# A change to a kernel

A Trainium2 kernel in raw Bass. Each change is traced through the code before it is run; then its result is given, and at the end why.

## The inputs

From the reference program:

~~~python
kernel_name = 'mk_cond_resid_d2_seqx_r4_1a945f'
~~~

The reference program's inputs, by name, type and shape:

~~~text
x: float32 [32, 256, 256]
itok_B_0_3: int32 [32]
itok_B_0_2: int32 [32]
L0_cond_lora_A: float32 [4, 16, 256]
L0_cond_lora_B: float32 [4, 256, 16]
L0_cond_lang_embed: float32 [4, 256]
L1_cond_W1: float32 [256, 64]
L1_cond_b1: float32 [64]
L1_cond_v: float32 [64]
~~~

## The kernel

This version passes the check below. Lines that stand in the diff are not repeated here, as marked.

~~~python
import concourse.bass as bass
from concourse import mybir
from contextlib import ExitStack
def lora_prompt_pool_kernel(
    nc: bass.Bass,
    x: bass.AP,
    prompt_type: bass.AP,
    language: bass.AP,
    lora_A: bass.AP,
    lora_B: bass.AP,
    lang_embed: bass.AP,
    W1: bass.AP,
    b1: bass.AP,
    v: bass.AP,
    out: bass.AP,
):
    fp32 = mybir.dt.float32
    bf16 = mybir.dt.bfloat16
    f32r = mybir.dt.float32r
    i32 = mybir.dt.int32
    ALU = mybir.AluOpType
    ACT = mybir.ActivationFunctionType
    B, S, D = x.shape
    L, R, _ = lora_A.shape
    A = W1.shape[1]
    P = 128
    NS = S // P
    ND = D // P
    NT = 3
    U = 8
    STEPS = B // U
    V = 4
    T0 = A
    REP = 3
    TL = T0 + (REP - 1) * R
    M = T0 + REP * R
    K = M + 2
    DZ = D + 2
    NEG = -1e30
    LOWEST = -3e38
    LOG2E = 1.4426950408889634
    ROUND = 12582912.0
    LN2_HI = 0.693359375
    LN2_LO = -2.12194440e-4
    LN2 = 0.6931471805599453
    NUDGE = 6e-5
    x_v = x.rearrange("b (c p) d -> b p c d", p=P)
    out_v = out.rearrange("b (c p) d -> b p c d", p=P)
    ctx = ExitStack()
    with ctx:
        def sb(name, shape, dt=fp32):
            return ctx.enter_context(nc.sbuf_tensor(name, shape, dt))
        def sem(name):
            return ctx.enter_context(nc.semaphore(name))
        x_in = sb("x_in", [P, U, NS, D])
        x1 = sb("x1", [P, B, NS, DZ])
        xT = sb("xT", [P, 2, ND, S])
        tanh = sb("tanh", [A, V, S])
        tT = sb("tT", [P, V, S], f32r)
        q = sb("q", [P, V, NS, S], f32r)
        y = sb("y", [P, V, NS, DZ])
        yh = sb("yh", [P, V, NS, DZ], f32r)
        yl = sb("yl", [P, V, NS, DZ], f32r)
        o = sb("o", [P, V, NS, D])
        wall = sb("wall", [P, L, ND, M])
        wallB = sb("wallB", [P, L, D])
        wsel = sb("wsel", [P, V, ND, M])
        wselB = sb("wselB", [P, V, D], f32r)
        mask = sb("mask", [P, NT, NS, S], bf16)
        pick = sb("pick", [P, B, P], bf16)
        picked = sb("picked", [P, B])
# ... lines 72 to 89 stand in the diff
        ids = sb("ids", [P, 2, B])
        lang_hot = sb("lang_hot", [L, B])
        part = sb("part", [P, 1])
        low = sb("low", [P, 1])
        sign = sb("sign", [P, 1])
        cnt_t = sb("cnt_t", [P, NT, NS])
        cnt = sb("cnt", [P, B, NS])
        hot = sb("hot", [P, NT, B])
        type_i = sb("type_i", [B, 1], i32)
        type_r = sb("type_r", [B, 1])
        hot_r = sb("hot_r", [B, NT])
        s_col = sb("s_col", [P, NS, B])
        n_col = sb("n_col", [P, NS, B])
        f_col = sb("f_col", [P, NS, B])
        g_col = sb("g_col", [P, NS, B])
        q_bias = sb("q_bias", [P, NS, B])
        n_row = sb("n_row", [B, S])
        pre = sb("pre", [B, S + 1])
        suf = sb("suf", [B, S + 1])
        m = sb("m", [B, 2, S])
# ... lines 110 to 123 stand in the diff
        consts = sem("consts")
        early_dve = sem("early_dve")
        link_d = sem("link_d")
        small_T = sem("small_T")
        G_ready = sem("G_ready")
        folded = sem("folded")
        lBx_ready = sem("lBx_ready")
        B_T = sem("B_T")
        wall_ready = sem("wall_ready")
        hB_ready = sem("hB_ready")
        wallB_ready = sem("wallB_ready")
        bias_L = sem("bias_L")
        bias_ready = sem("bias_ready")
        x_loaded = [sem(f"x_loaded{u}") for u in range(U)]
# ... lines 138 to 143 stand in the diff
        t_ready = sem("t_ready")
        lora_done = sem("lora_done")
        scored = sem("scored")
        x1_ready = sem("x1_ready")
        s_col_ready = sem("s_col_ready")
        s_row_done = sem("s_row_done")
        f_ready = sem("f_ready")
        g_ready = sem("g_ready")
        max_ready = sem("max_ready")
        arg_ready = sem("arg_ready")
        q_ready = sem("q_ready")
        y_ready = sem("y_ready")
        yh_ready = sem("yh_ready")
        yl_ready = sem("yl_ready")
# ... lines 158 to 164 stand in the diff
        def exists(i, u, ahead):
            return not isinstance(i, int) or 0 <= i * U + u + ahead < B
        def reused(i, u, slots):
            return not isinstance(i, int) or i * U + u >= slots
        def over(eng, body):
            for u in range(U):
                body(0, u)
            with eng.Fori(1, STEPS - 1) as i:
                for u in range(U):
                    body(i, u)
            for u in range(U):
                body(STEPS - 1, u)
# ... lines 177 to 183 stand in the diff
            def load(i, u):
                b = i * U + u
                if reused(i, u, U):
                    sp.wait_ge(x1_ready, b - U + 1)
                sp.dma_start(x_in[:, u, :, :], x_v[bass.ds(b, 1), :, :, :].rearrange("b p c d -> (b p) c d")
                             ).then_inc(x_loaded[u], 16)
            over(sp, load)
            def store(i, u):
                b = i * U + u
                sp.wait_ge(o_ready, b + 1)
                sp.dma_start(out_v[bass.ds(b, 1), :, :, :].rearrange("b p c d -> (b p) c d"), o[:, u % V, :, :]
                             ).then_inc(stored[u % V], 16)
            over(sp, store)
            for k in range(V):
                sp.wait_ge(stored[k], 16 * (B // V))
        @block.gpsimd
        def _(pool):
            nc.gpsimd.memset(ones[:], 1.0).then_inc(consts, 1)
            pool.wait_ge(consts, 1)
# ... lines 203 to 225 stand in the diff
                    nc.gpsimd.iota(cnt_t[:, t, c:c + 1], pattern=[[0, 1]], base=base, channel_multiplier=step,
                                   allow_small_or_imprecise_dtypes=True)
            for c in range(NS):
                for t, compare, base, step in ((0, ALU.is_ge, -c * P, 1), (1, ALU.is_ge, c * P, -1),
                                               (2, ALU.not_equal, c * P, -1)):
                    nc.gpsimd.affine_select(out=mask[:, t, c, :], in_=mask[:, t, c, :], compare_op=compare, fill=NEG,
                                            base=base, pattern=[[step, S]], channel_multiplier=-step)
            nc.gpsimd.memset(x1[:, :, :, D:DZ], 1.0).then_inc(consts, 1)
            def select(i, u):
# ... lines 235 to 248 stand in the diff
                pool.wait_ge(yh_ready, b + 1)
                if reused(i, u, V):
                    pool.wait_ge(pooled, b - V + 1)
                nc.gpsimd.tensor_tensor(yl[:, u % V, :, :], y[:, u % V, :, :], yh[:, u % V, :, :].bitcast(fp32), ALU.subtract
                                        ).then_inc(yl_ready, 1)
# ... lines 254 to 291 stand in the diff
                if reused(i, u, 2):
                    pe.wait_ge(xT_ready, b - 1)
                for c in range(ND):
                    for s in range(NS):
                        last = nc.tensor.transpose(xT_ps[u % 2][:, c * S + s * P:c * S + (s + 1) * P],
                                                   x_in[:, u, s, c * P:(c + 1) * P], ident[:])
                last.then_inc(transposed, 1)
            def project(i, u):
                b = i * U + u
                pe.wait_ge(xT_ready, b + 1)
                pe.wait_ge(w_selected, b + 1)
                if reused(i, u, 2):
                    pe.wait_ge(tanh_ready, b - 1)
                    pe.wait_ge(t_ready, b - 1)
                for c in range(ND):
                    last = nc.tensor.matmul(proj_ps[u % 2][0:M, 0:S], wsel[:, u % V, c, :],
                                            xT[:, u % 2, c, :], start=(c == 0), stop=(c == ND - 1))
                last.then_inc(projected, 1)
# ... lines 310 to 315 stand in the diff
                    last = nc.tensor.matmul(lora_ps[u % 2][:, s * D:(s + 1) * D], tT[T0:K, u % V, s * P:(s + 1) * P],
                                            wselB[T0:K, u % V, :], start=True, stop=True)
                last.then_inc(lora_done, 1)
                pe.wait_ge(tanh_ready, b + 1)
                for s in range(NS):
# ... lines 321 to 327 stand in the diff
                project(i, u)
                if exists(i, u, -2):
                    finish(*at(i, u, -2))
            over(pe, step)
            finish(STEPS - 1, U - 2)
            finish(STEPS - 1, U - 1)
            pe.wait_ge(s_col_ready, 1)
            for s in range(NS):
                last = nc.tensor.transpose(work_ps[0:B, s * P:(s + 1) * P], s_col[:, s, :], ident[:])
            last.then_inc(s_row_done, 1)
            pe.wait_ge(max_ready, 1)
            def argument(i, u):
                b = i * U + u
                kind = pe.value_load(ids_i[0:1, 1, bass.ds(b, 1)], min_val=0, max_val=NT - 1)
                if reused(i, u, 2):
                    pe.wait_ge(q_ready, b - 1)
                nc.tensor.matmul(arg_ps[u % 2][:, :], identb[:],
                                 mask[:, bass.ds(kind, 1), :, :].rearrange("p a c n -> p (a c n)"),
                                 start=True, stop=False)
                for s in range(NS):
                    last = nc.tensor.matmul(arg_ps[u % 2][:, s * S:(s + 1) * S],
                                            pick[:, bass.ds(b, 1), :].rearrange("p a n -> p (a n)"),
                                            parts[:], start=False, stop=(s == NS - 1))
                last.then_inc(arg_ready, 1)
            def pool_rows(i, u):
                b = i * U + u
                pe.wait_ge(q_ready, b + 1)
                pe.wait_ge(yl_ready, b + 1)
                if reused(i, u, 2):
                    pe.wait_ge(o_ready, b - 1)
# ... lines 358 to 364 stand in the diff
            def row_step(i, u):
                if exists(i, u, 1):
                    argument(*at(i, u, 1))
                pool_rows(i, u)
            over(pe, row_step)
# ... lines 370 to 388 stand in the diff
            last.then_inc(hB_ready, 1)
# ... lines 390 to 401 stand in the diff
                if reused(i, u, V):
                    act.wait_ge(scored, b - V + 1)
# ... lines 404 to 410 stand in the diff
                narrow(i, u)
            over(act, step)
            act.wait_ge(f_ready, 1)
# ... lines 414 to 420 stand in the diff
            def powers(i, u):
                b = i * U + u
                act.wait_ge(arg_ready, b + 1)
                if reused(i, u, V):
                    act.wait_ge(pooled, b - V + 1)
                for s in range(NS):
                    last = nc.scalar.activation(q[:, u % V, s, :], arg_ps[u % 2][:, s * S:(s + 1) * S], ACT.Exp,
                                                bias=q_bias[:, s, bass.ds(b, 1)], scale=LN2)
                last.then_inc(q_ready, 1)
            high_y(0, 0)
            high_y(0, 1)
            def row_step(i, u):
                powers(i, u)
                if exists(i, u, 2):
                    high_y(*at(i, u, 2))
            over(act, row_step)
        @block.vector
        def _(dve):
            chain = [0]
            def link(ins):
                chain[0] += 1
                ins.then_inc(link_d, 1)
                dve.wait_ge(link_d, chain[0])
            W = work_ps
            nc.vector.memset(tT[T0:P, :, :].bitcast(fp32), 1.0)
            nc.vector.memset(pre[:, 0:1], LOWEST)
            nc.vector.memset(suf[:, S:S + 1], LOWEST)
# ... lines 448 to 476 stand in the diff
                part_n = slice(n * 2 * D, (n + 1) * 2 * D)
# ... lines 478 to 483 stand in the diff
                nc.vector.tensor_tensor(tT[TL:M, u % V, :], proj_ps[u % 2][TL:M, 0:S], tT[TL:M, u % V, :].bitcast(fp32),
                                        ALU.subtract).then_inc(t_ready, 1)
            def add_lora(i, u):
                b = i * U + u
                dve.wait_ge(lora_done, b + 1)
                nc.vector.tensor_tensor(x1[:, bass.ds(b, 1), :, 0:D].rearrange("p a c d -> p (a c) d"),
# ... lines 490 to 501 stand in the diff
            link(nc.vector.tensor_scalar(n_col[:], s_col[:], LOG2E, ROUND, ALU.mult, ALU.add))
            link(nc.vector.tensor_scalar(n_col[:], n_col[:], ROUND, None, ALU.subtract))
# ... lines 504 to 567 stand in the diff
    import numpy as _np
    import concourse.bacc as _bacc
    from concourse import mybir as _mybir
    from concourse.bass_utils import run_bass_kernel_spmd as _run
    nc = _bacc.Bacc("TRN2", target_bir_lowering=False, num_devices=1)
    arrays, args = {}, []
    for name in _INS:
        a = _np.ascontiguousarray(inputs[name])
        arrays[f"in_{name}"] = a
        args.append(nc.dram_tensor(f"in_{name}", a.shape, _mybir.dt.from_np(a.dtype), kind="ExternalInput").ap())
    out = nc.dram_tensor("out", inputs["x"].shape, _mybir.dt.float32, kind="ExternalOutput").ap()
    lora_prompt_pool_kernel(nc, *args, out)
    r = _run(nc, [arrays], core_ids=[0])
    return r.results[0]["out"]
~~~

## The check

Each version is built for the chip and then run in the instruction-level simulator with its race detector on. The run must end, and the outputs must be finite and agree with the reference within bounds. A version can fail by a data race, a semaphore race, a deadlock, NaN or inf, wrong values, a read of memory that it has not written, or a refusal by the build. The simulator fills memory that was never written with NaN and refuses most reads of bytes that still belong to an earlier tile.

## Change 1, to the kernel above

~~~diff
--- before.py
+++ after.py
@@ -72,18 +72,18 @@
         ident = sb("ident", [P, P])
         identb = sb("identb", [P, P], bf16)
         ones = sb("ones", [P, P])
-        lA = sb("lA", [R, L, D])
         lAn = sb("lAn", [L * R, D])
         lB = sb("lB", [P, L * ND, R])
         lBx = sb("lBx", [P, L * ND, P])
         hB = sb("hB", [P, L * D], f32r)
         rB = sb("rB", [P, L * D])
         w1 = sb("w1", [P, ND, A])
-        G = sb("G", [R, L, A])
+        own = sb("own", [L * R, L])
+        G = sb("G", [L * R, L, A])
         b1r = sb("b1r", [1, A])
         v_sb = sb("v_sb", [A, 1])
         emb = sb("emb", [L, D])
-        embT = sb("embT", [P, L, ND])
+        embT = sb("embT", [P, ND * L])
         biasL = sb("biasL", [L, A])
         bias = sb("bias", [A, B])
         ids_i = sb("ids_i", [P, 2, B], i32)
@@ -110,14 +110,15 @@
         parts = sb("parts", [P, S], bf16)
         zc = sb("zc", [P, 2, NS])
         rz = sb("rz", [P, 2, NS])
-        bank = [ctx.enter_context(nc.psum_tensor(f"bank{i}", [P, 512], fp32)) for i in range(8)]
+        psum = ctx.enter_context(nc.psum_tensor("psum", [P, 8, 512], fp32))
+        bank = [psum[:, i, :] for i in range(8)]
         xT_ps = [bank[0], bank[1]]
         proj_ps = [bank[2], bank[3]]
         lora_ps = [bank[4], bank[5]]
         score_ps = bank[6]
         work_ps = bank[7]
         arg_ps = [bank[0], bank[1]]
-        pool_ps = [[bank[2], bank[3]], [bank[4], bank[5]]]
+        pool_ps = [psum[:, 2:4, :], psum[:, 4:6, :]]
         core_loaded = sem("core_loaded")
         more_loaded = sem("more_loaded")
         ident_ready = sem("ident_ready")
@@ -138,6 +139,7 @@
         transposed = sem("transposed")
         xT_ready = sem("xT_ready")
         w_selected = sem("w_selected")
+        b_selected = sem("b_selected")
         projected = sem("projected")
         tanh_ready = sem("tanh_ready")
         th_ready = sem("th_ready")
@@ -158,7 +160,7 @@
         pooled = sem("pooled")
         o_ready = sem("o_ready")
         stored = [sem(f"stored{k}") for k in range(V)]
-        N_CORE, N_MORE = 6, 4
+        N_CORE, N_MORE = 5, 5
         block = ctx.enter_context(nc.Block())
         def at(i, u, ahead):
             return i + (u + ahead) // U, (u + ahead) % U
@@ -177,7 +179,8 @@
         @block.sync
         def _(sp):
             for dst, src in (
-                (lAn[:], lora_A.rearrange("l r d -> (l r) d")),
+                (lB[:, 0:L, :], lora_B[:, 0:P, :].rearrange("l p r -> p l r")),
+                (lB[:, L:2 * L, :], lora_B[:, P:2 * P, :].rearrange("l p r -> p l r")),
                 (w1[:], W1.rearrange("(c p) a -> p c a", p=P)),
             ):
                 sp.dma_start(dst, src).then_inc(core_loaded, 16)
@@ -203,23 +206,28 @@
             for dst in (ident, identb):
                 nc.gpsimd.affine_select(out=dst[:], in_=ones[:], compare_op=ALU.is_equal, fill=0.0, base=0,
                                         pattern=[[-1, P]], channel_multiplier=1).then_inc(ident_ready, 1)
+            nc.gpsimd.affine_select(out=own[:], in_=ones[0:L * R, 0:L], compare_op=ALU.is_ge, fill=0.0, base=0,
+                                    pattern=[[-R, L]], channel_multiplier=1).then_inc(consts, 1)
+            pool.wait_ge(consts, 2)
+            nc.gpsimd.affine_select(out=own[:], in_=own[:], compare_op=ALU.is_ge, fill=0.0, base=R - 1,
+                                    pattern=[[R, L]], channel_multiplier=-1).then_inc(ident_ready, 1)
             nc.gpsimd.iota(part[:], pattern=[[0, 1]], base=0, channel_multiplier=1,
                            allow_small_or_imprecise_dtypes=True)
             nc.gpsimd.memset(low[:], 0.0)
             nc.gpsimd.memset(mask[:], 0.0)
             nc.gpsimd.memset(parts[:], 0.0).then_inc(consts, 1)
-            pool.wait_ge(consts, 2)
+            pool.wait_ge(consts, 3)
             nc.gpsimd.affine_select(out=low[:], in_=low[:], compare_op=ALU.not_equal, fill=1.0, base=-(K - 1),
                                     pattern=[[0, 1]], channel_multiplier=1).then_inc(consts, 1)
-            pool.wait_ge(consts, 3)
+            pool.wait_ge(consts, 4)
             nc.gpsimd.affine_select(out=sign[:], in_=ones[:, 0:1], compare_op=ALU.is_ge, fill=0.0, base=-(T0 + R),
                                     pattern=[[0, 1]], channel_multiplier=1).then_inc(consts, 1)
-            pool.wait_ge(consts, 4)
+            pool.wait_ge(consts, 5)
             nc.gpsimd.affine_select(out=sign[:], in_=sign[:], compare_op=ALU.is_ge, fill=0.0, base=T0 + 2 * R - 1,
                                     pattern=[[0, 1]], channel_multiplier=-1).then_inc(consts, 1)
-            pool.wait_ge(consts, 5)
+            pool.wait_ge(consts, 6)
             nc.gpsimd.tensor_tensor(low[:], low[:], sign[:], ALU.add).then_inc(consts, 1)
-            pool.wait_ge(consts, 6)
+            pool.wait_ge(consts, 7)
             nc.gpsimd.tensor_scalar(sign[:], low[:], -2.0, 1.0, ALU.mult, ALU.add).then_inc(consts, 1)
             for c in range(NS):
                 for t, base, step in ((0, c * P + 1, 1), (1, S - c * P, -1), (2, S - 1, 0)):
@@ -235,14 +243,11 @@
                 b = i * U + u
                 lang = pool.value_load(ids_i[0:1, 0, bass.ds(b, 1)], min_val=0, max_val=L - 1)
                 if reused(i, u, V):
-                    pool.wait_ge(lora_done, b - V + 1)
-                nc.gpsimd.tensor_copy(wsel[:, u % V, :, :], wall[:, bass.ds(lang, 1), :, :].rearrange("p a c n -> p (a c) n"))
-                if isinstance(i, int) and i == 0 and u == 0:
-                    pool.wait_ge(wallB_ready, 1)
-                nc.gpsimd.tensor_copy(wselB[:, u % V, :], wallB[:, bass.ds(lang, 1), :].rearrange("p a n -> p (a n)")
+                    pool.wait_ge(projected, b - V + 1)
+                nc.gpsimd.tensor_copy(wsel[:, u % V, :, :], wall[:, bass.ds(lang, 1), :, :].rearrange("p a c n -> p (a c) n")
                                       ).then_inc(w_selected, 1)
             pool.wait_ge(more_loaded, 16 * N_MORE)
-            pool.wait_ge(wall_ready, 1)
+            pool.wait_ge(wall_ready, 2)
             over(pool, select)
             def low_y(i, u):
                 b = i * U + u
@@ -254,38 +259,6 @@
             over(pool, low_y)
         @block.tensor
         def _(pe):
-            W = work_ps
-            pe.wait_ge(core_loaded, 16 * N_CORE)
-            pe.wait_ge(ident_ready, 2)
-            for c in range(ND):
-                nc.tensor.transpose(W[:, 64 * c:64 * c + L * R], lAn[:, c * P:(c + 1) * P], ident[0:L * R, 0:L * R])
-                nc.tensor.transpose(W[:, 128 + L * c:128 + L * (c + 1)], emb[:, c * P:(c + 1) * P], ident[0:L, 0:L])
-            for l in range(L):
-                for c in range(ND):
-                    last = nc.tensor.matmul(W[0:R, 192 + A * l:192 + A * (l + 1)], lB[:, l * ND + c, :], w1[:, c, :],
-                                            start=(c == 0), stop=(c == ND - 1))
-            last.then_inc(small_T, 1)
-            pe.wait_ge(G_ready, 1)
-            for l in range(L):
-                for c in range(ND):
-                    last = nc.tensor.matmul(bank[2][:, (l * ND + c) * A:(l * ND + c + 1) * A], lA[:, l, c * P:(c + 1) * P],
-                                            G[:, l, :], start=True, stop=True)
-            last.then_inc(folded, 1)
-            pe.wait_ge(lBx_ready, 1)
-            pe.wait_ge(more_loaded, 16 * N_MORE)
-            for c in range(ND):
-                nc.tensor.matmul(bank[3][0:L, 0:A], embT[:, :, c], w1[:, c, :], start=(c == 0), stop=False)
-            nc.tensor.matmul(bank[3][0:L, 0:A], ones[0:1, 0:L], b1r[:], start=False, stop=True).then_inc(bias_L, 1)
-            pe.wait_ge(lBx_ready, 1)
-            for l in range(L):
-                for c in range(ND):
-                    last = nc.tensor.transpose(bank[4 + l // 2][:, (l % 2) * D + c * P:(l % 2) * D + (c + 1) * P],
-                                               lBx[:, l * ND + c, :], ident[:])
-            last.then_inc(B_T, 1)
-            pe.wait_ge(bias_L, 2)
-            nc.tensor.matmul(bank[6][0:A, 0:B], biasL[:], lang_hot[:], start=True, stop=True).then_inc(bias_L, 1)
-            pe.wait_ge(wallB_ready, 1)
-            pe.wait_ge(bias_ready, 1)
             def transpose(i, u):
                 b = i * U + u
                 pe.wait_ge(x_loaded[u], 16 * (i + 1))
@@ -310,6 +283,7 @@
             def finish(i, u):
                 b = i * U + u
                 pe.wait_ge(t_ready, b + 1)
+                pe.wait_ge(b_selected, b + 1)
                 if reused(i, u, 2):
                     pe.wait_ge(x1_ready, b - 1)
                 for s in range(NS):
@@ -321,7 +295,35 @@
                     last = nc.tensor.matmul(score_ps[:, bass.ds(b * NS + s, 1)], tanh[:, u % V, s * P:(s + 1) * P],
                                             v_sb[:], start=True, stop=True)
                 last.then_inc(scored, 1)
+            W = work_ps
+            pe.wait_ge(core_loaded, 16 * N_CORE)
+            pe.wait_ge(ident_ready, 3)
+            for c in range(ND):
+                nc.tensor.matmul(W[0:L * R, 192:192 + A], lB[:, c * L:(c + 1) * L, :].rearrange("p l r -> p (l r)"), w1[:, c, :],
+                                 start=(c == 0), stop=(c == ND - 1))
+            for c in range(ND):
+                nc.tensor.transpose(bank[5][:, 64 * c:64 * c + L * R], lAn[:, c * P:(c + 1) * P], ident[0:L * R, 0:L * R])
+                last = nc.tensor.transpose(W[:, 128 + L * c:128 + L * (c + 1)], emb[:, c * P:(c + 1) * P], ident[0:L, 0:L])
+            last.then_inc(small_T, 1)
             transpose(0, 0)
+            pe.wait_ge(G_ready, 1)
+            for c in range(ND):
+                last = nc.tensor.matmul(bank[2 + c][:, 0:L * A], lAn[:, c * P:(c + 1) * P],
+                                        G[:].rearrange("k l a -> k (l a)"), start=True, stop=True)
+            last.then_inc(folded, 1)
+            pe.wait_ge(more_loaded, 16 * N_MORE)
+            pe.wait_ge(lBx_ready, 1)
+            for c in range(ND):
+                nc.tensor.matmul(bank[6][0:L, B:B + A], embT[:, c * L:(c + 1) * L], w1[:, c, :], start=(c == 0), stop=False)
+            nc.tensor.matmul(bank[6][0:L, B:B + A], ones[0:1, 0:L], b1r[:], start=False, stop=True).then_inc(bias_L, 1)
+            pe.wait_ge(wall_ready, 2)
+            for l in range(L):
+                for c in range(ND):
+                    last = nc.tensor.transpose(bank[4 + l // 2][:, (l % 2) * D + c * P:(l % 2) * D + (c + 1) * P],
+                                               lBx[:, c * L + l, :], ident[:])
+            last.then_inc(B_T, 1)
+            pe.wait_ge(bias_L, 2)
+            nc.tensor.matmul(bank[6][0:A, 0:B], biasL[:], lang_hot[:], start=True, stop=True).then_inc(bias_L, 1)
             def step(i, u):
                 if exists(i, u, 1):
                     transpose(*at(i, u, 1))
@@ -358,7 +360,7 @@
                 for j in range(NS):
                     for s in range(NS):
                         for k, part_y in enumerate((yh, yl)):
-                            last = nc.tensor.matmul(pool_ps[u % 2][j][:, 0:DZ], q[:, u % V, s, j * P:(j + 1) * P],
+                            last = nc.tensor.matmul(pool_ps[u % 2][:, j, 0:DZ], q[:, u % V, s, j * P:(j + 1) * P],
                                                     part_y[:, u % V, s, :], start=(s + k == 0), stop=(s + k == NS))
                 last.then_inc(pooled, 1)
             argument(0, 0)
@@ -370,19 +372,30 @@
         @block.scalar
         def _(act):
             for dst, src in (
-                (lB[:], lora_B.rearrange("l (c p) r -> p (l c) r", p=P)),
-                (lA[:], lora_A.rearrange("l r d -> r l d")),
+                (lAn[:], lora_A.rearrange("l r d -> (l r) d")),
                 (emb[:], lang_embed),
-                (v_sb[:], v.rearrange("(a o) -> a o", o=1)),
             ):
                 act.dma_start(dst, src).then_inc(core_loaded, 16)
             for dst, src in (
                 (ids_i[:, 0, :], language.rearrange("(a n) -> a n", a=1).to_broadcast([P, B])),
                 (b1r[:], b1.rearrange("(o a) -> o a", o=1)),
+                (v_sb[:], v.rearrange("(a o) -> a o", o=1)),
                 (ids_i[:, 1, :], prompt_type.rearrange("(a n) -> a n", a=1).to_broadcast([P, B])),
                 (type_i[:], prompt_type.rearrange("(n a) -> n a", a=1)),
             ):
                 act.dma_start(dst, src).then_inc(more_loaded, 16)
+            def copy_xT(i, u):
+                b = i * U + u
+                act.wait_ge(transposed, b + 1)
+                if reused(i, u, 2):
+                    act.wait_ge(projected, b - 1)
+                nc.scalar.copy(xT[:, u % 2, :, :].rearrange("p c n -> p (c n)"), xT_ps[u % 2][:]).then_inc(xT_ready, 1)
+            act.wait_ge(small_T, 1)
+            for k in range(REP):
+                last = nc.scalar.copy(wall[:, :, :, A + k * R:A + (k + 1) * R],
+                                      bank[5][:, 0:128].rearrange("p (c l r) -> p l c r", c=ND, l=L))
+            last.then_inc(wall_ready, 1)
+            copy_xT(0, 0)
             act.wait_ge(B_T, 1)
             for n in range(L // 2):
                 last = nc.scalar.copy(hB[:, n * 2 * D:(n + 1) * 2 * D], bank[4 + n][:])
@@ -390,12 +403,6 @@
             act.wait_ge(bias_L, 3)
             nc.scalar.copy(bias[:], bank[6][0:A, 0:B]).then_inc(bias_ready, 1)
             act.wait_ge(bias_ready, 1)
-            def copy_xT(i, u):
-                b = i * U + u
-                act.wait_ge(transposed, b + 1)
-                if reused(i, u, 2):
-                    act.wait_ge(projected, b - 1)
-                nc.scalar.copy(xT[:, u % 2, :, :].rearrange("p c n -> p (c n)"), xT_ps[u % 2][:]).then_inc(xT_ready, 1)
             def narrow(i, u):
                 b = i * U + u
                 act.wait_ge(projected, b + 1)
@@ -404,7 +411,6 @@
                 nc.scalar.copy(tT[T0:M, u % V, :], proj_ps[u % 2][T0:M, 0:S]).then_inc(th_ready, 1)
                 nc.scalar.activation(tanh[:, u % V, :], proj_ps[u % 2][0:A, 0:S], ACT.Tanh,
                                      bias=bias[:, bass.ds(b, 1)]).then_inc(tanh_ready, 1)
-            copy_xT(0, 0)
             def step(i, u):
                 if exists(i, u, 1):
                     copy_xT(*at(i, u, 1))
@@ -414,7 +420,7 @@
             nc.scalar.activation(g_col[:], f_col[:], ACT.Exp).then_inc(g_ready, 1)
             def high_y(i, u):
                 b = i * U + u
-                act.wait_ge(y_ready, b + 1)
+                act.wait_ge(y_ready, (b + 1) * NS)
                 if reused(i, u, V):
                     act.wait_ge(pooled, b - V + 1)
                 nc.scalar.copy(yh[:, u % V, :, :], y[:, u % V, :, :]).then_inc(yh_ready, 1)
@@ -448,29 +454,27 @@
             link(nc.vector.memset(lBx[:], 0.0))
             dve.wait_ge(ident_ready, 2)
             link(nc.vector.tensor_tensor(picked[:], ident[:, 0:B], ident[:, B:2 * B], ALU.add))
-            link(nc.vector.tensor_tensor(picked[:], picked[:], ident[:, 2 * B:3 * B], ALU.add))
             nc.vector.tensor_scalar(pick[:], picked[:].rearrange("p (b a) -> p b a", a=1).to_broadcast([P, B, P]),
                                     -1.0, None, ALU.mult).then_inc(early_dve, 1)
             dve.wait_ge(small_T, 1)
-            nc.vector.tensor_copy(G[:].rearrange("r l a -> r (l a)"), W[0:R, 192:192 + L * A]).then_inc(G_ready, 1)
-            for k in range(REP):
-                nc.vector.tensor_copy(wall[:, :, :, A + k * R:A + (k + 1) * R],
-                                      W[:, 0:128].rearrange("p (c l r) -> p l c r", c=ND, l=L))
-            link(nc.vector.tensor_copy(embT[:], W[:, 128:128 + ND * L].rearrange("p (c l) -> p l c", c=ND)))
+            dve.wait_ge(ident_ready, 3)
+            for l in range(L):
+                last = nc.vector.tensor_scalar(G[:, l, :], W[0:L * R, 192:192 + A], own[:, l:l + 1], None, ALU.mult)
+            last.then_inc(G_ready, 1)
+            link(nc.vector.tensor_copy(embT[:], W[:, 128:128 + ND * L]))
             for k in range(REP):
                 nc.vector.tensor_copy(lBx[:, :, T0 + k * R:T0 + (k + 1) * R], lB[:])
-            nc.vector.tensor_copy(lBx[:, :, M:K], embT[:].rearrange("p l (c a) -> p (l c) a", a=1).to_broadcast([P, L * ND, 2])
+            nc.vector.tensor_copy(lBx[:, :, M:K], embT[:].rearrange("p (k a) -> p k a", a=1).to_broadcast([P, L * ND, 2])
                                   ).then_inc(lBx_ready, 1)
             dve.wait_ge(folded, 1)
             for l in range(L):
-                last = nc.vector.tensor_tensor(wall[:, l, :, 0:A], bank[2][:, l * ND * A:(l + 1) * ND * A].rearrange("p (c a) -> p c a", c=ND),
-                                               w1[:], ALU.add)
+                last = nc.vector.tensor_tensor(wall[:, l, :, 0:A], psum[:, 2:4, l * A:(l + 1) * A], w1[:], ALU.add)
             last.then_inc(wall_ready, 1)
             dve.wait_ge(more_loaded, 16 * N_MORE)
             link(nc.vector.tensor_copy(ids[:], ids_i[:]))
             dve.wait_ge(bias_L, 1)
-            nc.vector.tensor_copy(biasL[:], bank[3][0:L, 0:A])
-            dve.wait_ge(consts, 8)
+            nc.vector.tensor_copy(biasL[:], bank[6][0:L, B:B + A])
+            dve.wait_ge(consts, 9)
             nc.vector.tensor_scalar(lang_hot[:], ids[0:L, 0, :], part[0:L, :], None, ALU.is_equal).then_inc(bias_L, 1)
             dve.wait_ge(hB_ready, 1)
             for n in range(L // 2):
@@ -478,6 +482,26 @@
                 link(nc.vector.tensor_scalar(rB[:, part_n], bank[4 + n][:], low[:], None, ALU.mult))
             nc.vector.scalar_tensor_tensor(wallB[:].rearrange("p l d -> p (l d)"), hB[:].bitcast(fp32),
                                            sign[:], rB[:], ALU.mult, ALU.add).then_inc(wallB_ready, 1)
+            link(nc.vector.tensor_copy(type_r[:], type_i[:]))
+            for t in range(NT):
+                nc.vector.tensor_single_scalar(hot[:, t, :], ids[:, 1, :], float(t), op=ALU.is_equal)
+                link(nc.vector.tensor_single_scalar(hot_r[:, t:t + 1], type_r[:], float(t), op=ALU.is_equal))
+            for t in range(NT):
+                for c in range(NS):
+                    if t == 0:
+                        last = nc.vector.tensor_scalar(cnt[:, :, c], hot[:, t, :], cnt_t[:, t, c:c + 1], None, ALU.mult)
+                    else:
+                        last = nc.vector.scalar_tensor_tensor(cnt[:, :, c], hot[:, t, :], cnt_t[:, t, c:c + 1],
+                                                              cnt[:, :, c], ALU.mult, ALU.add)
+                link(last)
+            def select_B(i, u):
+                b = i * U + u
+                lang = dve.value_load(ids_i[0:1, 0, bass.ds(b, 1)], min_val=0, max_val=L - 1)
+                if reused(i, u, V):
+                    dve.wait_ge(lora_done, b - V + 1)
+                nc.vector.tensor_copy(wselB[:, u % V, :], wallB[:, bass.ds(lang, 1), :].rearrange("p a n -> p (a n)")
+                                      ).then_inc(b_selected, 1)
+            dve.wait_ge(wallB_ready, 1)
             def low_t(i, u):
                 b = i * U + u
                 dve.wait_ge(th_ready, b + 1)
@@ -490,12 +514,19 @@
                                         lora_ps[u % 2][:].rearrange("p (c d) -> p c d", c=NS),
                                         x_in[:, u, :, :], ALU.add).then_inc(x1_ready, 1)
             def step(i, u):
+                select_B(i, u)
                 low_t(i, u)
                 if exists(i, u, -2):
                     add_lora(*at(i, u, -2))
             over(dve, step)
             add_lora(STEPS - 1, U - 2)
             add_lora(STEPS - 1, U - 1)
+            def weigh(i, u, s):
+                b = i * U + u
+                if s == 0 and reused(i, u, V):
+                    dve.wait_ge(yl_ready, b - V + 1)
+                nc.vector.tensor_scalar(y[:, u % V, s, :], x1[:, bass.ds(b, 1), s, :].rearrange("p a d -> p (a d)"),
+                                        g_col[:, s, bass.ds(b, 1)], None, ALU.mult).then_inc(y_ready, 1)
             dve.wait_ge(scored, B)
             nc.vector.tensor_copy(s_col[:], score_ps[:, 0:B * NS].rearrange("p (b s) -> p s b", s=NS)).then_inc(s_col_ready, 1)
             dve.wait_ge(s_col_ready, 1)
@@ -504,64 +535,55 @@
             link(nc.vector.scalar_tensor_tensor(f_col[:], n_col[:], -LN2_HI, s_col[:], ALU.mult, ALU.add))
             nc.vector.scalar_tensor_tensor(f_col[:], n_col[:], -LN2_LO, f_col[:], ALU.mult, ALU.add).then_inc(f_ready, 1)
             nc.vector.tensor_scalar(q_bias[:], n_col[:], LN2, NUDGE, ALU.mult, ALU.add)
-            link(nc.vector.tensor_copy(type_r[:], type_i[:]))
-            for t in range(NT):
-                nc.vector.tensor_single_scalar(hot[:, t, :], ids[:, 1, :], float(t), op=ALU.is_equal)
-                link(nc.vector.tensor_single_scalar(hot_r[:, t:t + 1], type_r[:], float(t), op=ALU.is_equal))
             dve.wait_ge(s_row_done, 1)
             link(nc.vector.tensor_scalar(n_row[:], work_ps[0:B, 0:S], LOG2E, ROUND, ALU.mult, ALU.add))
             link(nc.vector.tensor_scalar(n_row[:], n_row[:], ROUND, None, ALU.subtract))
-            link(nc.vector.tensor_tensor_scan(pre[:, 1:S + 1], n_row[:], n_row[:], LOWEST, ALU.max, ALU.max))
+            nc.vector.tensor_tensor_scan(pre[:, 1:S + 1], n_row[:], n_row[:], LOWEST, ALU.max, ALU.max)
             link(nc.vector.tensor_tensor_scan(suf[:, S - 1::-1], n_row[:, ::-1], n_row[:, ::-1], LOWEST, ALU.max, ALU.max))
-            link(nc.vector.tensor_tensor(m[:, 0, :], pre[:, 0:S], suf[:, 1:S + 1], ALU.max))
-            link(nc.vector.tensor_scalar(m[:, 1, :], m[:, 0, :], hot_r[:, 2:3], None, ALU.mult))
-            link(nc.vector.scalar_tensor_tensor(m[:, 0, :], pre[:, 1:S + 1], hot_r[:, 0:1], m[:, 1, :], ALU.mult, ALU.add))
-            link(nc.vector.scalar_tensor_tensor(m[:, 1, :], suf[:, 0:S], hot_r[:, 1:2], m[:, 0, :], ALU.mult, ALU.add))
+            nc.vector.tensor_tensor(m[:, 0, :], pre[:, 0:S], suf[:, 1:S + 1], ALU.max).then_inc(link_d, 1)
+            chain[0] += 1
+            dve.wait_ge(g_ready, 1)
+            weigh(0, 0, 0)
+            dve.wait_ge(link_d, chain[0])
+            nc.vector.tensor_scalar(m[:, 1, :], m[:, 0, :], hot_r[:, 2:3], None, ALU.mult).then_inc(link_d, 1)
+            chain[0] += 1
+            weigh(0, 0, 1)
+            dve.wait_ge(link_d, chain[0])
+            nc.vector.scalar_tensor_tensor(m[:, 0, :], pre[:, 1:S + 1], hot_r[:, 0:1], m[:, 1, :], ALU.mult, ALU.add
+                                           ).then_inc(link_d, 1)
+            chain[0] += 1
+            weigh(0, 1, 0)
+            dve.wait_ge(link_d, chain[0])
+            nc.vector.scalar_tensor_tensor(m[:, 1, :], suf[:, 0:S], hot_r[:, 1:2], m[:, 0, :], ALU.mult, ALU.add
+                                           ).then_inc(link_d, 1)
+            chain[0] += 1
+            weigh(0, 1, 1)
+            dve.wait_ge(link_d, chain[0])
             link(nc.vector.tensor_copy(parts[0:B, :], m[:, 1, :]))
-            link(nc.vector.tensor_tensor(m[:, 0, :], m[:, 1, :], parts[0:B, :], ALU.subtract))
-            link(nc.vector.tensor_copy(parts[B:2 * B, :], m[:, 0, :]))
-            link(nc.vector.tensor_copy(m[:, 1, :], parts[B:2 * B, :]))
-            nc.vector.tensor_tensor(parts[2 * B:3 * B, :], m[:, 0, :], m[:, 1, :], ALU.subtract).then_inc(max_ready, 1)
-            def weigh(i, u):
-                b = i * U + u
-                if reused(i, u, V):
-                    dve.wait_ge(yl_ready, b - V + 1)
-                for s in range(NS):
-                    last = nc.vector.tensor_scalar(y[:, u % V, s, :], x1[:, bass.ds(b, 1), s, :].rearrange("p a d -> p (a d)"),
-                                                   g_col[:, s, bass.ds(b, 1)], None, ALU.mult)
-                last.then_inc(y_ready, 1)
-            dve.wait_ge(g_ready, 1)
-            weigh(0, 0)
-            weigh(0, 1)
-            for c in range(NS):
-                link(nc.vector.tensor_scalar(cnt[:, :, c], hot[:, 0, :], cnt_t[:, 0, c:c + 1], None, ALU.mult))
-                for t in range(1, NT):
-                    link(nc.vector.scalar_tensor_tensor(cnt[:, :, c], hot[:, t, :], cnt_t[:, t, c:c + 1],
-                                                        cnt[:, :, c], ALU.mult, ALU.add))
+            nc.vector.tensor_tensor(parts[B:2 * B, :], m[:, 1, :], parts[0:B, :], ALU.subtract).then_inc(max_ready, 1)
             chain0 = chain[0]
             def output(i, u):
                 b = i * U + u
                 k = u % 2
                 n = b * 2 + chain0
                 dve.wait_ge(pooled, b + 1)
-                for j in range(NS):
-                    last = nc.vector.tensor_tensor(zc[:, k, j:j + 1], pool_ps[k][j][:, D:D + 1], cnt[:, bass.ds(b, 1), j], ALU.mult)
-                last.then_inc(link_d, 1)
+                nc.vector.tensor_tensor(zc[:, k, :], pool_ps[k][:, :, D], cnt[:, bass.ds(b, 1), :].rearrange("p a c -> p (a c)"),
+                                        ALU.mult).then_inc(link_d, 1)
+                if exists(i, u, 2):
+                    weigh(*at(i, u, 2), 0)
                 dve.wait_ge(link_d, n + 1)
                 nc.vector.reciprocal(rz[:, k, :], zc[:, k, :]).then_inc(link_d, 1)
+                if exists(i, u, 2):
+                    weigh(*at(i, u, 2), 1)
                 dve.wait_ge(link_d, n + 2)
                 if reused(i, u, V):
                     dve.wait_ge(stored[u % V], i * (16 * U // V) + 16 * (u // V))
                 for j in range(NS):
-                    last = nc.vector.scalar_tensor_tensor(o[:, u % V, j, :], pool_ps[k][j][:, 0:D], rz[:, k, j:j + 1],
+                    last = nc.vector.scalar_tensor_tensor(o[:, u % V, j, :], pool_ps[k][:, j, 0:D], rz[:, k, j:j + 1],
                                                           x1[:, bass.ds(b, 1), j, 0:D].rearrange("p a d -> p (a d)"),
                                                           ALU.mult, ALU.add)
                 last.then_inc(o_ready, 1)
-            def row_step(i, u):
-                if exists(i, u, 2):
-                    weigh(*at(i, u, 2))
-                output(i, u)
-            over(dve, row_step)
+            over(dve, output)
 _INS = ['x', 'itok_B_0_2', 'itok_B_0_3', 'L0_cond_lora_A', 'L0_cond_lora_B', 'L0_cond_lang_embed',
         'L1_cond_W1', 'L1_cond_b1', 'L1_cond_v']
 def kernel(**inputs):
~~~

### Trace

1. Hunks in order.
- Buffers: `lA` goes, `own` is new, `G` becomes [L*R, L, A], `embT` becomes flat [P, ND*L].
- PSUM: one tensor `psum` [P,8,512] with `bank[i]` as views; `pool_ps` becomes pairs 2:4 and 4:6.
- Semaphores: `b_selected` is new; N_CORE, N_MORE = 5, 5.
- sync: `lB` in two loads, `lAn` moved to the ACT queue.
- Pool: `own` built; `consts` thresholds shift by one; `select` copies only `wsel`.
- PE: setup reordered around `transpose(0, 0)`; `finish` waits `b_selected`.
- ACT: copies `wall` LoRA columns out of bank 5; early `copy_xT(0,0)`; `y_ready` counted by NS.
- DVE: two-row `picked`, masked `G`, `wall` add over banks 2:4, `biasL` from bank 6, early `cnt`, `select_B`, split `weigh`, two-way `parts`, merged `zc`.

2. Shapes. Bank 5 columns 0:128 as `(c l r)` with stride 64 gives L*R = 64 with ND = 2; `hB` slices of 2*D filling a 512 bank give D = 256. `bank[4 + l // 2]` with `bank[6]` and `work_ps` kept apart fits L = 4, R = 16. The old `W` layout 192 + L*A within 512, and the old `bank[2]` holding L*ND*A, fit A = 64. `parts[2 * B:3 * B]` in 128 rows fits B = 32. The values are inferred; the layouts below agree with them.

3. DMA counts. Core: `lB` twice, `w1`, `lAn`, `emb` = 5. More: ids, `b1r`, `v_sb`, ids, `type_i` = 5. Is `v_sb` still loaded before use? `finish` follows `pe.wait_ge(more_loaded, 16 * N_MORE)` in PE order. Yes. All waits take the full total.

4. Pool counts. `consts`: ones 1, first `own` 2, `parts` 3, low 4, sign 5, sign 6, low 7, sign 8, x1 memset 9. Each wait (2 through 7) matches its producer, and DVE's `consts, 9` matches the last. `ident_ready` reaches 2 with `identb` and 3 with the second `own`. The second select reads what the first wrote, behind `pool.wait_ge(consts, 2)`, as the Trainium skill's GPSIMD reference asks for consecutive Pool instructions in general. Values: p - R*l >= 0 and R-1 - p + R*l >= 0, a block indicator.

5. Folding algebra. `lB` is now c-major: index c*L+l. The PE product over c gives rows (l r), 64 partitions, at columns 192:256 of bank 7. `G[:, l, :]` keeps only block l by `own[:, l:l+1]`. Then `lAn[:, cP:..]` against G gives [128, 256] in bank 2+c, column block l, which is the old per-language product, since other rows are zero. The DVE add reads `psum[:, 2:4, l*A:(l+1)*A]` as [P, 2, 64], matching `w1`. All 64 rows of G are written for each l before `G_ready`.

6. Does the later transpose in bank 7 damage the product? The group closes with stop at c = 1, and the transposes write columns 128:136. The Trainium skill's PSUM page says start clears bits, not data. Closed.

7. `lBx` index. DVE copies `lB` and flat `embT`, both (c l); PE reads `lBx[:, c * L + l, :]` into column (l%2)*D + c*P. Consistent. `embT[:, c*L:(c+1)*L]` is [128, 4] for the bias matmul. The copy of `embT` is linked before `lBx[M:K]` reads it.

8. PSUM banks in setup. ACT reads bank 5 after `small_T`; PE meanwhile writes banks 0, 2, 3, 6. PE reaches bank 4/5 only after `wall_ready, 2`, whose two increments are one ACT and one DVE, and no wait asks for 1. DVE's reads of banks 2 and 3 also end before that increment; `project` waits `w_selected`, which follows it. Bank 6: PE writes columns 32:96, DVE reads after `bias_L` 1, PE writes 0:32 after 2, ACT reads after 3. The first score write waits `tanh_ready`, after ACT's bias copy. So the deleted `bias_ready` wait on PE is covered. Bank 7: DVE reads G and `embT`; the next PE write is the late `s_col` transpose.

9. Could the deleted `wallB_ready` wait on PE let `finish` write bank 4 while DVE reads it for `rB`? `pe.wait_ge(b_selected, b + 1)` stands first. `select_B(0)` comes after the `rB` ops and `dve.wait_ge(wallB_ready, 1)`, and `rB` waited `hB_ready`, so ACT's reads are done as well.

10. Setup cycle. PE small_T -> transpose(0,0) needs only x DMA. DVE makes G_ready, lBx_ready, waits folded; PE gives folded, then waits lBx_ready, issues bias_L 1, waits wall_ready 2. ACT gives wall, copies xT, waits B_T. DVE then reaches bias_L 2 while PE issues B_T; ACT gives hB_ready. No circle.

11. Slot reuse. `wsel` slot b%4: `projected >= b-3` covers batch b-4. `wselB`: at b = 4 DVE waits `lora_done >= 1`; PE runs finish(0) in step 2. Middle b = 13: needs 10 batches, and finish(9) was in PE step 11. DVE is in step 13 and its step 12 gave x1 for batch 10, beyond what finish(9) requires. At b = 31: 28 required, finish(27) runs in PE step 29. `ids_i` read by `dve.value_load` follows DVE's `more_loaded` wait.

12. Count and hot. `type_r` is linked, each `hot_r` link also follows `hot`; `cnt` for t = 0 writes both c, then a link, then t = 1, then t = 2. Nothing reads an unordered value. `q_bias` precedes `max_ready` on DVE, and ACT's use follows `arg_ready`.

13. Scans. `pre` loses its own link; does the max read it early? `suf` follows and its completion is waited. The Trainium skill describes VectorE's queue as strict FIFO, and its VectorE page gives a semaphore or one intervening DVE op as removing the stale read; here both stand between. The interleaved m chain waits `link_d` before every use or overwrite of m; `weigh` touches only y.

14. Precision of two parts. `n_row` is rounded to integers, and every selected entry has a finite maximum, because pre[0:S] and suf[1:S+1] are never both LOWEST. An integer below 2^16 splits exactly into two bf16 numbers. `picked` adds rows b and B+b only; rows from 2B have zero weight and zeroed `parts`. The last subtract has both inputs at partition 0 and output at partition B, as the old split also wrote. Closed unless scores exceed tens of thousands, which tanh times v makes implausible.

15. y counts. Each `weigh` half increments, so batch b ends at 2(b+1), ACT's threshold. Before the loop: batches 0 and 1, total 4. output(0) weighs batch 2, total 6. Only s = 0 waits `yl_ready`, guarding both halves: batch 4 needs 1, and `yl` of 0 implies `yh` of 0. Last: output(29) weighs 31, total 64.

16. Does weighing after the `pooled` wait lock? weigh(b+2) needs pooled(b), which needs powers(b) and yl(b). ACT runs powers(b) before high_y(b+2), and yl(b) came from output(b-2). argument(b+1) precedes pool_rows(b) and needs q of b-1. Free of a cycle.

17. `zc` merge: `pool_ps[k][:, :, D]` is [P, 2] at a 512-element step, one PSUM input and one SBUF input. This is legal under the skill's limit of one PSUM tensor input. Banks 2:4 are read while PE writes 4:6; batch b+2 waits `o_ready >= b+1`. `link_d` rises two per batch, matching n. `rz[k]` is rewritten after a `link_d` wait behind the older o ops.

18. Forecast: every moved read has its writer and wait. The riskiest new access is `finish` writing bank 4 without PE's old `wallB_ready` wait, closed by `pe.wait_ge(b_selected, b + 1)`. The remaining doubt is how the builder takes the eight-bank tensor and its views. A pass is expected.

Verdict before the run: it passes the check (chance of passing: 87 in 100).

### Result

The version passed the check.

## Why change 1 passed

A near version failed with a data race:

~~~text
PsumBankConflict: PSUM bank conflict (core 0): Activation READ(psum) and the earlier DVE READ(psum) both use PSUM bank 7, partitions 0-31, and nothing orders them: the earlier instruction is DVE instruction #8 and engine Activation is only synchronized with DVE instructions through #0.
Prior Instruction I-2968 : DVE TensorScalarPtr out=[dt.float32@G_set+64:[[256, 64], [1, 64]]] in=[dt.float32@psum_set+3776:[[4096, 64], [1, 64]], dt.float32@own_set+1:[[4, 64], [1, 1]]] op0=AluOpType.mult reverse0=False op1=AluOpType.bypass reverse1=False apply_transpose=False is_tensor_scalar_addr=False is_scalar_tensor_tensor=False is_tensor_tensor_scan=False negate_second_output=False 
[cut]
~~~

From that version to this one:

~~~diff
--- before.py
+++ after.py
@@ -303,5 +303,5 @@
                                  start=(c == 0), stop=(c == ND - 1))
             for c in range(ND):
-                nc.tensor.transpose(W[:, 64 * c:64 * c + L * R], lAn[:, c * P:(c + 1) * P], ident[0:L * R, 0:L * R])
+                nc.tensor.transpose(bank[5][:, 64 * c:64 * c + L * R], lAn[:, c * P:(c + 1) * P], ident[0:L * R, 0:L * R])
                 last = nc.tensor.transpose(W[:, 128 + L * c:128 + L * (c + 1)], emb[:, c * P:(c + 1) * P], ident[0:L, 0:L])
             last.then_inc(small_T, 1)
@@ -317,4 +317,5 @@
                 nc.tensor.matmul(bank[6][0:L, B:B + A], embT[:, c * L:(c + 1) * L], w1[:, c, :], start=(c == 0), stop=False)
             nc.tensor.matmul(bank[6][0:L, B:B + A], ones[0:1, 0:L], b1r[:], start=False, stop=True).then_inc(bias_L, 1)
+            pe.wait_ge(wall_ready, 2)
             for l in range(L):
                 for c in range(ND):
@@ -393,5 +394,5 @@
             for k in range(REP):
                 last = nc.scalar.copy(wall[:, :, :, A + k * R:A + (k + 1) * R],
-                                      work_ps[:, 0:128].rearrange("p (c l r) -> p l c r", c=ND, l=L))
+                                      bank[5][:, 0:128].rearrange("p (c l r) -> p l c r", c=ND, l=L))
             last.then_inc(wall_ready, 1)
             copy_xT(0, 0)
~~~

The fragile place is the setup work that moved to ACT. After `small_T`, DVE reads bank 7 (`W[0:L * R, 192:192 + A]`, then `W[:, 128:128 + ND * L]`) while ACT copies the LoRA columns of `wall`. Nothing orders the two engines there. In the near version ACT read `work_ps[:, 0:128]`, also bank 7. The message names DVE's `G` multiply at offset 3776 = 7*512 + 192 against an Activation READ on partitions 0-31.

Disjoint columns and two reads do not help. The Trainium skill's PSUM page counts ACT-read with VectorE-read in one bank and quadrant as a collision with wrong data, so the message and the page agree. That rule decides the case.

The printed version puts the `lAn` transposes in `bank[5]` and reads them there, so ACT has bank 5 and DVE bank 7. Bank 5 is later a target of `bank[4 + l // 2]`. `lBx_ready` comes from DVE only, so `pe.wait_ge(wall_ready, 2)`, which needs ACT's increment, holds PE until ACT's copies end. No run of a version with the move but without that wait is shown. In the kernel before the change, DVE alone made the `G`, `wall` and `embT` copies from bank 7, so its queue kept them apart.

On a chip. No chip run of this version is shown, and a pass in the simulator leaves that open.

The trace in hindsight. The forecast was right. Step 8 decided it: it gives ACT bank 5, DVE bank 7, and finds both increments of `wall_ready` before PE reuses bank 5. It never sets the two unordered reads after `small_T` side by side, and step 18 ranks bank 4 in `finish` as riskiest instead. Step 4 puts one citation too widely: the GPSIMD page asks for the wait where a Pool instruction reads partitions that a different core wrote in the preceding one, not for consecutive Pool instructions in general, and both selects on `own` cover the same partitions from partition 0. Its counts and the verdict do not rest on that. Step 2 inferred its sizes; the message's strides 4096, 256 and 4 bear out eight banks of 512, L*A = 256 and L = 4. Step 14 guessed at score size. The pass settles, in the simulator, step 18's doubt about how the builder takes the eight-bank tensor and its views.

To carry over. When part of a PSUM evacuation moves from one engine to another, check that the two engines' accesses to the same bank and quadrant are ordered, reads against reads and disjoint columns included. If the data moves to another bank, check that bank's next writer waits for the new reader.
